# A change to a kernel

A Trainium2 kernel in raw Bass. Each change is traced through the code before it is run; then its result is given, and at the end why.

## The inputs

From the reference program:

~~~python
kernel_name = 'mk_adj_ffn_d1_adj_r2_12a894'
_drawn_inputs = setup_inputs
def setup_inputs(seed: int=0):
    np.random.seed(seed)
    _w = jnp.asarray
    def _rec_inputs():
        import jax
        import jax.numpy as jnp
        _gk = jax.random.key(seed)
        x = -0.0005207 + 1.001 * jax.random.normal(jax.random.fold_in(_gk, 1), (4096, 128), jnp.float32)
        _a = jax.random.bernoulli(jax.random.fold_in(_gk, 2), 0.00195312, (4096, 4096))
        _af = _a.astype(jnp.float32)
        adj = _af
        return (x, adj)
    x, adj = _rec_inputs()
    def _L0_gnn_setup():
        import jax, jax.numpy as jnp
        import numpy as np
        N, M, D = (4096, 4096, 128)
        GAMMA = 0.1
        NEG = -9000000000000000.0
        XAVIER_GAIN = 1.414
        key = jax.random.key(seed)
        k1, k2, k3, k4, k5 = jax.random.split(key, 5)
        input1 = jax.random.normal(k1, (N, D), dtype=jnp.float32)
        input2 = jax.random.normal(k2, (M, D), dtype=jnp.float32)
        adj = (jax.random.uniform(k3, (N, M)) < 0.004).astype(jnp.float32)
        std = XAVIER_GAIN * float(np.sqrt(2.0 / (D + 1)))
        a1 = jax.random.normal(k4, (D, 1), dtype=jnp.float32) * std
        a2 = jax.random.normal(k5, (D, 1), dtype=jnp.float32) * std
        return {'input1': input1, 'input2': input2, 'adj': adj, 'a1': a1, 'a2': a2}
    _L0_gnn_all = _L0_gnn_setup()
    _L0_gnn_in = {k: v for k, v in _L0_gnn_all.items() if k in ('input2', 'a1', 'a2')}
    del _L0_gnn_all
    def _L0_ffn_setup():
        import jax, jax.numpy as jnp
        import numpy as np
        IN_CH = 128
        OUT_CH = 128
        key = jax.random.key(seed)
        kx, kw, kb = jax.random.split(key, 3)
        x = jax.random.normal(kx, (8, 2048, IN_CH), dtype=jnp.float32)
        bound = 1.0 / np.sqrt(IN_CH)
        weight = jax.random.uniform(kw, (OUT_CH, IN_CH), dtype=jnp.float32, minval=-bound, maxval=bound)
        bias = jax.random.uniform(kb, (OUT_CH,), dtype=jnp.float32, minval=-bound, maxval=bound)
        return {'x': x, 'weight': weight, 'bias': bias}
    _L0_ffn_all = _L0_ffn_setup()
    _L0_ffn_in = {k: v for k, v in _L0_ffn_all.items() if k in ('weight', 'bias')}
    del _L0_ffn_all
    return {'x': x, 'adj': adj, 'L0_gnn_input2': _L0_gnn_in['input2'], 'L0_gnn_a1': _L0_gnn_in['a1'], 'L0_gnn_a2': _L0_gnn_in['a2'], 'L0_ffn_weight': _L0_ffn_in['weight'], 'L0_ffn_bias': _L0_ffn_in['bias']}
def setup_inputs(seed=0):
    import zlib
    import numpy as np
    out = dict(_drawn_inputs(seed))
    spreads = {}
    factors = {'L0_ffn_bias': 3.466}
    for name, (base, spread) in spreads.items():
        noise = np.random.default_rng([zlib.crc32(name.encode()), seed]).standard_normal(out[name].shape)
        drawn = base * np.exp(spread * noise) if base else spread * noise
        out[name] = jnp.asarray(drawn.astype(out[name].dtype))
    for name, factor in factors.items():
        out[name] = (out[name] * factor).astype(out[name].dtype)
    return out
~~~

## The kernel

This version passes the check below. Parts that the changes do not touch are left out, as marked.

~~~python
from contextlib import ExitStack
from math import log
import concourse.bass as bass
from concourse import mybir
ALU = mybir.AluOpType
ACT = mybir.ActivationFunctionType
AX = mybir.AxisListType
F32 = mybir.dt.float32
F16 = mybir.dt.float16
I32 = mybir.dt.int32
BF16 = mybir.dt.bfloat16
P = 128
N, M, D = 4096, 4096, 128
TILES = 2
CHUNK = TILES * P
CHUNKS = N // CHUNK
JT = M // P
QUARTERS = 4
QJ = JT // QUARTERS
BUFS = 4
WC = D + 1
EPS = 1e-5
SLOPE = 0.2
GAMMA = 0.1
WSCALE = 4096.0
LOSCALE = 2048.0
STEEP = -1e30
TINY = 1e-30
EPI = 7
PRE = 7
S2_RANGE = 17.0
RANGE_AT = CHUNKS - 2
IN2_LIMIT = 65000.0
IN2_FLOOR = 16.0
NEG = 9e15
GEN = 31
PAIRED = range(3, CHUNKS - 2)
SPREAD = 5
def gnn_ffn(nc, x, adj, in2, a_pair, w_t, bias, s1_rows, out):
    with ExitStack() as ctx:
        def sb(name, shape, dt):
            return ctx.enter_context(nc.sbuf_tensor(name, shape, dt))
        def ps(name, shape, dt):
            return ctx.enter_context(nc.psum_tensor(name, shape, dt))
        def sem(name):
            return ctx.enter_context(nc.semaphore(name))
# ... lines 47 to 61 left out
        late = sb("late", [P, 5, TILES * D], F32)
        xn = late[:, 0, :].rearrange("p (t d) -> p t d", d=D)
        xn_t = late[:, 1, :]
        x1_bias = late[:, 2, :].rearrange("p (t d) -> p t d", d=D)
        o_buf = [late[:, 3 + b, :] for b in range(2)]
        product_out = plus[0][:, :, :].rearrange("p a b -> p (a b)").bitcast(F32)
        a1_bc = sb("a1_bc", [P, D], F32)
        a2_bc = steep[:, 1, QJ - 1, :].bitcast(F32)
        bias_bc = sb("bias_bc", [P, D], F32)
        wt_sb = sb("wt_sb", [P, D], F32)
        ident = sb("ident", [P, P], F32)
        ones = sb("ones", [P, P], F32)
        neg_half = sb("neg_half", [P, TILES], F32)
        s2 = sb("s2", [P, JT], F32)
        steep_s2 = sb("steep_s2", [P, JT], F32)
        s2_max = sb("s2_max", [P, 1], F32)
        top = sb("top", [P, 1], F32)
        g_col = sb("g_col", [P, 1], F32)
        bd_arg = sb("bd_arg", [P, 2, JT], F32)
        bd = sb("bd", [P, 2, JT], F32)
        d_lifted = sb("d_lifted", [P, JT], F32)
        b_lifted = sb("b_lifted", [P, JT], F32)
        b_rest = sb("b_rest", [P, JT], F32)
        x_pre = [sb(f"x_pre{b}", [P, TILES, D], F32) for b in range(2)]
        x_res = [sb(f"x_res{b}", [P, TILES, D], F32) for b in range(2)]
        pre_st = sb("pre_st", [P, TILES, 6], F32)
        pre_mv = sb("pre_mv", [P, TILES, 2], F32)
        pre_dot = [sb(f"pre_dot{b}", [P, TILES], F32) for b in range(2)]
        pre_var = sb("pre_var", [P, TILES], F32)
        pre_rstd = [sb(f"pre_rstd{b}", [P, TILES], F32) for b in range(2)]
        pre_s1 = [sb(f"pre_s1_{b}", [P, TILES], F32) for b in range(2)]
        pre_h = sb("pre_h", [P, TILES], F32)
        ac_arg = [sb(f"ac_arg{b}", [P, 3, TILES], F32) for b in range(2)]
        ac = [sb(f"ac{b}", [P, 3, TILES], F32) for b in range(2)]
        s1_bc = [sb(f"s1_bc{b}", [P, CHUNK], F32) for b in range(2)]
        num = [sb(f"num{t}", [P, WC], F32) for t in range(TILES)]
        num2 = [sb(f"num2_{t}", [P, WC], F32) for t in range(TILES)]
        lin = [sb(f"lin{t}", [P, D], F32) for t in range(TILES)]
        lin2 = [[sb(f"lin2_{b}_{t}", [P, D], F32) for t in range(TILES)] for b in range(2)]
        zc = [sb(f"zc{t}", [P, 3], F32) for t in range(TILES)]
        deg = [[sb(f"deg{b}_{t}", [P, 1], F32) for t in range(TILES)] for b in range(2)]
        x1 = [sb(f"x1_{b}", [P, TILES, D], F32) for b in range(2)]
        post_st = sb("post_st", [P, TILES, 6], F32)
        post_mv = sb("post_mv", [P, TILES, 2], F32)
        post_var = sb("post_var", [P, TILES], F32)
        post_rstd = sb("post_rstd", [P, TILES], F32)
        in2_top = sb("in2_top", [P, QUARTERS], F32)
        range_col = sb("range_col", [P, 8], F32)
        outside = sb("outside", [1, 1], I32)
        acc_y = [ps(f"acc_y{t}", [P, 512], F32) for t in range(TILES)]
        acc_u = [ps(f"acc_u{t}", [P, 512], F32) for t in range(TILES)]
        acc_v = [ps(f"acc_v{t}", [P, 512], F32) for t in range(TILES)]
        turned = ps("turned", [P, 512], F32)
        small = ps("small", [P, 512], F32)
        xnt_ps = turned[:, 0:CHUNK]
        ffn_ps = small[:, 0:CHUNK]
        spread_ps = small[:, CHUNK:2 * CHUNK]
        a_row = late[0:1, 0, :]
        a_ps = turned[:, 0:2 * D]
        outside_ps = small[0:1, CHUNK:CHUNK + 1]
        def as_f32(buf):
            return buf[:, :, :].rearrange("p a b -> p (a b)").bitcast(F32).rearrange(
                "p (q r) -> p q r", q=2)
        halves = [as_f32(plus[0]), as_f32(plus[1])]
        gen_e = [halves[q // 2][:, q % 2, :] for q in range(QUARTERS)]
        halves_m = [as_f32(minus[0]), as_f32(minus[1])]
        gen_mask = [halves_m[q // 2][:, q % 2, :] for q in range(QUARTERS)]
        gen_in2 = weights[0][:, :].bitcast(F32).rearrange(
            "p (t d) -> p t d", d=WC)
        gen_max = weights[2][:, :].bitcast(F32)[:, 0:QUARTERS * CHUNK]
        gen_mcol = post_var
        g_ps = acc_v[1][:, 0:P]
        g_bc_ps = acc_v[1][:, P:P + 1]
        in2_landed = [sem(f"in2_landed{q}") for q in range(QUARTERS)]
        a_landed = sem("a_landed")
        a_spread = sem("a_spread")
        a_ready = sem("a_ready")
        ffn_w_landed = sem("ffn_w_landed")
        adj_landed = [[sem(f"adj_landed{b}_{q}") for q in range(QUARTERS)] for b in range(BUFS)]
        xpre_landed = [sem(f"xpre_landed{b}") for b in range(2)]
        xres_landed = [sem(f"xres_landed{b}") for b in range(2)]
        out_stored = [sem(f"out_stored{b}") for b in range(2)]
        s1_stored = [sem(f"s1_stored{b}") for b in range(2)]
        s1_spread = sem("s1_spread")
        s1_ready = sem("s1_ready")
        s1_landed = [sem(f"s1_landed{b}") for b in range(2)]
        consts_ready = sem("consts_ready")
        ident_zeroed = sem("ident_zeroed")
        waits_apart = sem("waits_apart")
        range_step = sem("range_step")
        range_ops = sem("range_ops")
        outside_summed = sem("outside_summed")
        outside_ready = sem("outside_ready")
        gen_weights = sem("gen_weights")
        gen_ones = sem("gen_ones")
        gen_loaded = sem("gen_loaded")
        gen_step = sem("gen_step")
        gen_stored = sem("gen_stored")
        wy_high = sem("wy_high")
        wy_ready = sem("wy_ready")
        s2_ready = sem("s2_ready")
        s2_signs = sem("s2_signs")
        smax_ready = sem("smax_ready")
        smax_turned = sem("smax_turned")
        top_ready = sem("top_ready")
# ... lines 167 to 191 left out
        lin_step = sem("lin_step")
        y_left = sem("y_left")
        tile_left = sem("tile_left")
        post_stats = sem("post_stats")
        post_moments = sem("post_moments")
        post_pool = sem("post_pool")
        xn_ready = sem("xn_ready")
        xn_turned = sem("xn_turned")
        xnt_ready = sem("xnt_ready")
        ffn_done = sem("ffn_done")
        x1b_ready = sem("x1b_ready")
        out_ready = sem("out_ready")
        def cols(tile):
            return slice(tile * P, (tile + 1) * P)
        def run_slots(slot):
            for c in range(CHUNKS):
                slot(c, c % BUFS)
        def landed(n, b):
            return 16 * (n // 2 + 1)
        def s1_in(n, b):
            return 16 * ((n - b) // 2 - (SPREAD - b + 1) // 2 + 1)
        def adj_in(n, f):
            return 16 * (n // BUFS + 1)
        def inner(c):
            return c >= 1
        def ahead(c, k):
            return c + k < CHUNKS
        def wait_apart(eng, signal, value):
            eng.wait_ge(signal, value)
            eng.sem_inc(waits_apart)
        def range_left(eng):
            eng.wait_ge(outside_ready, 1)
            return eng.value_load(outside[0:1, 0:1], min_val=0, max_val=P)
        block = ctx.enter_context(nc.Block())
        @block.sync
        def _(sp):
            def store_s1(n, b):
                if n < SPREAD:
                    sp.wait_ge(s1_ready, n + 1)
                    sp.dma_start(s1_rows[n:n + 1, :], s1_bc[b][0:1, :]).then_inc(s1_stored[b], 16)
                else:
                    sp.wait_ge(pre_pool, PRE * n + 3)
                    sp.dma_start(s1_rows[n].rearrange("(t p) -> p t", p=P), pre_s1[b][:, :],
                                 allow_slow_non_contiguous=True).then_inc(s1_stored[b], 16)
                    sp.wait_ge(s1_stored[b], landed(n, b))
                    sp.wait_ge(steep_done, 4 * n - 4)
                    sp.dma_start(s1_bc[b][:, :], s1_rows[n].partition_broadcast(P)).then_inc(s1_landed[b], 16)
# ... lines 239 to 249 left out
            for c in range(CHUNKS):
# ... lines 251 to 254 left out
                if c + 2 < CHUNKS:
                    sp.wait_ge(y_left, 2 * c + 2)
                    sp.dma_start(x_res[b][:, :, :], x[c + 2]).then_inc(xres_landed[b], 16)
                if c == 0:
                    sp.dma_start(wt_sb[:, :], w_t).then_inc(ffn_w_landed, 16)
                    sp.dma_start(bias_bc[:, :], bias.partition_broadcast(P)).then_inc(ffn_w_landed, 16)
                if c >= 2:
                    sp.wait_ge(out_ready, c - 1)
                    sp.dma_start(out[c - 2], o_buf[b]).then_inc(out_stored[b], 16)
                if c + 2 < CHUNKS:
                    store_s1(c + 2, b)
            sp.wait_ge(out_ready, CHUNKS - 1)
            sp.dma_start(out[CHUNKS - 2], o_buf[CHUNKS % 2]).then_inc(out_stored[CHUNKS % 2], 16)
            last = (CHUNKS - 1) % 2
            for t in range(TILES):
                sp.wait_ge(out_ready, CHUNKS + t)
                sp.dma_start(out[CHUNKS - 1][:, cols(t)], o_buf[last][:, cols(t)]).then_inc(out_stored[last], 16)
            count = range_left(sp)
            for b in range(2):
                sp.wait_ge(out_stored[b], 16 * CHUNKS // 2 + (16 if b == last else 0))
            for b in range(2):
                sp.wait_ge(s1_stored[b], 16 * CHUNKS // 2)
            with sp.If(count != 0):
                sp.dma_start(gen_in2[:, :, 0:D], in2.rearrange("p q j d -> p (q j) d")).then_inc(gen_weights, 16)
                with sp.Fori(0, CHUNKS) as n:
# ... lines 280 to 283 left out
                    sp.wait_ge(gen_step, GEN * n + GEN)
                    sp.dma_start(out[n], o_buf[0]).then_inc(gen_stored, 16)
                    wait_apart(sp, gen_stored, 16 * n + 16)
        @block.gpsimd
        def _(pool):
# ... lines 289 to 294 left out
            def load_adj(n, quarters=range(QUARTERS)):
                for q in quarters:
                    nc.gpsimd.dma_start(
                        adj_b[n % BUFS][:, q * QJ:(q + 1) * QJ, :].rearrange("p a b -> p (a b)"),
                        adj[n, q]).then_inc(adj_landed[n % BUFS][q], 16)
            def row_sums(n, b):
                wait_apart(pool, pre_moments, TILES * (n + 1))
                nc.gpsimd.tensor_scalar(pre_var[:, :], pre_mv[:, :, 1], EPS, None,
                                        ALU.add).then_inc(pre_pool, 1)
                pool.wait_ge(pre_pool, PRE * n + 1)
                nc.gpsimd.tensor_tensor(pre_rstd[b][:, :], pre_var[:, :], neg_half[:, :],
# ... lines 306 to 315 left out
            def factors(n, b, first):
# ... lines 317 to 319 left out
                nc.gpsimd.tensor_scalar(pre_h[:, :], pre_s1[b][:, :], g_col[:, 0:1], None,
                                        ALU.add).then_inc(pre_pool, 1)
                wait_apart(pool, pre_pool, PRE * n + 4)
                nc.gpsimd.tensor_scalar(ac_arg[b][:, 0, :], pre_h[:, :], 1.0 - SLOPE, 0.0,
# ... lines 324 to 327 left out
                nc.gpsimd.tensor_scalar(ac_arg[b][:, 1, :], ac_arg[b][:, 0, :], -log(LOSCALE), None,
                                        ALU.add).then_inc(pre_pool, 1)
            def post(n, b):
                wait_apart(pool, post_moments, TILES * (n + 1))
                nc.gpsimd.tensor_scalar(post_var[:, :], post_mv[:, :, 1], EPS, None,
                                        ALU.add).then_inc(post_pool, 1)
                pool.wait_ge(post_pool, 2 * n + 1)
                nc.gpsimd.tensor_tensor(post_rstd[:, :], post_var[:, :], neg_half[:, :],
                                        ALU.pow).then_inc(post_pool, 1)
                if not inner(n):
                    pool.wait_ge(ffn_w_landed, 32)
                else:
                    pool.wait_ge(out_ready, n)
                for t in range(TILES):
                    last_add = nc.gpsimd.tensor_tensor(x1_bias[:, t, :], x1[b][:, t, :], bias_bc[:, :], ALU.add)
                last_add.then_inc(x1b_ready, 1)
            def factor_columns():
# ... lines 345 to 353 left out
                nc.gpsimd.tensor_tensor(b_rest[:, :], b_lifted[:, :], w_u[:, :, 0, D],
                                        ALU.subtract).then_inc(lifted, 1)
                nc.gpsimd.tensor_tensor(w_v[:, :, 1, D], d_lifted[:, :], w_v[:, :, 0, D],
                                        ALU.subtract).then_inc(factor_cols, 1)
                pool.wait_ge(lifted, 5)
                nc.gpsimd.tensor_scalar(w_u[:, :, 1, D], b_rest[:, :], LOSCALE, 1.0, ALU.mult, ALU.mult)\
# ... lines 360 to 383 left out
            def last_rstd(n, t):
                wait_apart(pool, post_moments, TILES * n + t + 1)
                nc.gpsimd.tensor_scalar(post_var[:, t:t + 1], post_mv[:, t, 1:2], EPS, None,
                                        ALU.add).then_inc(post_pool, 1)
                pool.wait_ge(post_pool, 2 * n + 2 * t + 1)
                nc.gpsimd.tensor_tensor(post_rstd[:, t:t + 1], post_var[:, t:t + 1], neg_half[:, t:t + 1],
                                        ALU.pow).then_inc(post_pool, 1)
            def last_bias(n, t, b):
                wait_apart(pool, epi_step, EPI * (2 * n + t) + EPI)
                nc.gpsimd.tensor_tensor(x1_bias[:, t, :], x1[b][:, t, :], bias_bc[:, :], ALU.add)\
                    .then_inc(x1b_ready, 1)
            last = CHUNKS - 1
            last_rstd(last, 0)
            pool.wait_ge(out_ready, last)
            last_bias(last, 0, last % 2)
            last_bias(last, 1, last % 2)
            last_rstd(last, 1)
            with pool.If(range_left(pool) != 0):
                with pool.Fori(0, CHUNKS) as n:
                    wait_apart(pool, gen_step, GEN * n + 23)
                    nc.gpsimd.tensor_scalar(post_var[:, :], post_mv[:, :, 1], EPS, None,
                                            ALU.add).then_inc(gen_step, 1)
                    pool.wait_ge(gen_step, GEN * n + 24)
                    nc.gpsimd.tensor_tensor(post_rstd[:, :], post_var[:, :], neg_half[:, :],
                                            ALU.pow).then_inc(gen_step, 1)
        @block.scalar
        def _(act):
            def sign_tests(n, q, b):
                h = q % 2
                if q >= 2 or n >= 1:
                    act.wait_ge(plus_ready, 4 * n + q - 1)
                for k in range(QJ):
                    jt = q * QJ + k
                    ins = nc.scalar.activation(steep[:, h, k, :], s1_bc[b][:, :], ACT.Relu,
                                               bias=steep_s2[:, jt:jt + 1], scale=STEEP)
                ins.then_inc(steep_done, 1)
            def exps(n, b):
                act.wait_ge(pre_pool, PRE * (n + 1))
                if n >= 2:
                    act.wait_ge(tile_left, 2 * n - 2)
                nc.scalar.activation(ac[b][:, :, :], ac_arg[b][:, :, :], ACT.Exp).then_inc(ac_ready, 1)
            def numerator(n, t, b):
                act.wait_ge(u_done, 2 * n + t + 1)
                act.wait_ge(ac_ready, n + 1)
                nc.scalar.activation(num[t][:, :], acc_u[t][:, 0:WC], ACT.Copy,
                                     scale=ac[b][:, 0, t:t + 1]).then_inc(num_ready, 1)
            def copy_spread(n, b):
                act.wait_ge(s1_spread, n + 1)
                if n >= 2:
                    act.wait_ge(steep_done, 4 * n - 4)
                    act.wait_ge(plus_ready, 4 * n - 4)
                    act.wait_ge(s1_stored[b], landed(n, b) - 16)
                nc.scalar.activation(s1_bc[b][:, :], spread_ps, ACT.Copy).then_inc(s1_ready, 1)
            def copy_turned(n):
                act.wait_ge(xn_turned, n + 1)
                if inner(n):
                    act.wait_ge(ffn_done, n)
                nc.scalar.activation(xn_t, xnt_ps, ACT.Copy).then_inc(xnt_ready, 1)
            act.wait_ge(a_spread, 1)
            nc.scalar.activation(a1_bc[:, :], a_ps[:, 0:D], ACT.Copy).then_inc(a_ready, 1)
# ... lines 444 to 448 left out
            def high_u(q):
                act.wait_ge(u_val, q + 1)
                nc.scalar.activation(w_u[:, q * QJ:(q + 1) * QJ, 0, 0:D], val_u[q % 2], ACT.Copy,
                                     scale=1.0 / LOSCALE).then_inc(u_high, 1)
            def high_v(q):
                act.wait_ge(v_val, q + 1)
                nc.scalar.activation(w_v[:, q * QJ:(q + 1) * QJ, 0, 0:D], val_v[q % 2], ACT.Copy,
                                     scale=WSCALE).then_inc(v_high, 1)
            def value_v(q):
                if q >= 2:
                    act.wait_ge(v_low, q - 1)
                for k in range(QJ):
                    jt = q * QJ + k
                    ins = nc.scalar.activation(val_v[q % 2][:, k, :], in2_f[:, jt, :], ACT.Copy,
                                               scale=bd[:, 1, jt:jt + 1])
                ins.then_inc(v_val, 1)
# ... lines 465 to 484 left out
                def prepare(q):
                    if ahead(c, 1):
                        if q == 0 and c + 1 < SPREAD:
                            act.wait_ge(s1_ready, c + 2)
                        elif q == 0:
                            act.wait_ge(s1_landed[1 - b], s1_in(c + 1, 1 - b))
                        sign_tests(c + 1, q, 1 - b)
# ... lines 492 to 511 left out
            for t in range(TILES):
                act.wait_ge(xn_turned, CHUNKS + t)
                if t == 0:
                    act.wait_ge(ffn_done, CHUNKS - 1)
                nc.scalar.activation(xn_t[:, cols(t)], xnt_ps[:, cols(t)], ACT.Copy).then_inc(xnt_ready, 1)
            with act.If(range_left(act) != 0):
                with act.Fori(0, CHUNKS) as n:
# ... lines 519 to 523 left out
        def _(pe):
            def turn(n):
                pe.wait_ge(xn_ready, n + 1)
                if inner(n):
                    pe.wait_ge(xnt_ready, n)
                for t in range(TILES):
                    ins = nc.tensor.transpose(xnt_ps[:, cols(t)], xn[:, t, :], ident[:, :])
                ins.then_inc(xn_turned, 1)
            def spread(n, b):
                pe.wait_ge(pre_pool, PRE * n + 3)
                if n >= 1:
                    pe.wait_ge(s1_ready, n)
                if n >= 4:
                    pe.wait_ge(out_ready, n - 3)
                for t in range(TILES):
                    ins = nc.tensor.matmul(spread_ps[:, cols(t)], pre_s1[b][:, t:t + 1].to_broadcast([P, P]),
                                           ident[:, :], start=True, stop=True)
                ins.then_inc(s1_spread, 1)
            def linear(n):
                pe.wait_ge(xnt_ready, n + 1)
                pe.wait_ge(s1_ready, min(n + 4, SPREAD))
                if inner(n):
                    pe.wait_ge(out_ready, n)
                if n == RANGE_AT:
                    pe.wait_ge(range_step, 5)
# ... lines 549 to 554 left out
            def quarter(acc, left, right, t, q, width=2 * WC):
                for jt in range(q * QJ, (q + 1) * QJ):
                    ins = nc.tensor.matmul(acc[:, 0:width], left[:, jt, cols(t)],
                                           right[:, jt, :, :].rearrange("p a b -> p (a b)")[:, 0:width],
                                           start=(jt == 0), stop=(jt == JT - 1))
                return ins
            def pair(acc, left, right, q, width=2 * WC):
                ends = [None] * TILES
                for jt in range(q * QJ, (q + 1) * QJ):
                    for t in range(TILES):
                        ends[t] = nc.tensor.matmul(acc[t][:, 0:width], left[:, jt, cols(t)],
                                                   right[:, jt, :, :].rearrange("p a b -> p (a b)")[:, 0:width],
                                                   start=(jt == 0), stop=(jt == JT - 1))
                return ends
            def product(acc, left, right, t, ready, c):
                for q in range(QUARTERS):
                    if t == 0:
                        pe.wait_ge(ready, 4 * c + q + 1)
                    ins = quarter(acc, left, right, t, q)
                return ins
            pe.wait_ge(consts_ready, 1)
            pe.wait_ge(a_landed, 16)
            nc.tensor.matmul(a_ps, ones[0:1, :], a_row, start=True, stop=True).then_inc(a_spread, 1)
            spread(0, 0)
            pe.wait_ge(smax_ready, 1)
            nc.tensor.transpose(g_ps[0:1, :], s2_max[:, :], ident[:, :]).then_inc(smax_turned, 1)
            pe.wait_ge(top_ready, 1)
            nc.tensor.matmul(g_bc_ps, ones[0:1, :], top[0:1, :], start=True, stop=True).then_inc(top_spread, 1)
            def y_product(n, t, f):
                pe.wait_ge(y_left, 2 * n + t - 1)
                for q in range(QUARTERS):
                    if t == 0:
                        pe.wait_ge(adj_landed[f][q], adj_in(n, f))
                    ins = quarter(acc_y[t], adj_b[f], w_y, t, q, WC + D)
                ins.then_inc(y_done, 1)
            def masked_pair(acc, left, right, ready, signal, c):
                for q in range(QUARTERS):
                    pe.wait_ge(ready, 4 * c + q + 1)
                    ends = pair(acc, left, right, q)
                for ins in ends:
                    ins.then_inc(signal, 1)
            def y_pair(n, f):
                pe.wait_ge(y_left, 2 * n)
                for q in range(QUARTERS):
                    pe.wait_ge(adj_landed[f][q], adj_in(n, f))
                    ends = pair(acc_y, adj_b[f], w_y, q, WC + D)
                for ins in ends:
                    ins.then_inc(y_done, 1)
            def y_quarter(n, q):
                if n and q == 0:
                    pe.wait_ge(y_left, 2 * n)
                pe.wait_ge(adj_landed[n][q], 16)
                ends = pair(acc_y, adj_b[n], w_y, q, WC + D)
                if q == QUARTERS - 1:
                    for ins in ends:
                        ins.then_inc(y_done, 1)
# ... lines 611 to 647 left out
            def slot(c, f):
# ... lines 649 to 658 left out
                    linear(c - 1)
                    for q in range(QUARTERS - 1):
                        quarter(acc_v[1], minus[b], w_v, 1, q)
                    turn_tile(0)
                    quarter(acc_v[1], minus[b], w_v, 1, QUARTERS - 1).then_inc(tile_done, 1)
                    return
                if c == 1:
                    for q in range(QUARTERS):
                        masked_quarter(1, q)
                    spread(3, 1)
                    pe.wait_ge(ffn_w_landed, 32)
                    turn(0)
                elif c in PAIRED:
                    pe.wait_ge(tile_left, 2 * c)
                    masked_pair(acc_u, plus[b], w_u, plus_ready, u_done, c)
                    if c + 2 < SPREAD:
                        spread(c + 2, b)
                    turn(c - 1)
                    masked_pair(acc_v, minus[b], w_v, minus_ready, tile_done, c)
                    y_pair(c + 2, (f + 2) % BUFS)
                    linear(c - 1)
                    return
                else:
                    for t in range(TILES):
                        pe.wait_ge(tile_left, 2 * c + t - 1)
                        product(acc_u[t], plus[b], w_u, t, plus_ready, c).then_inc(u_done, 1)
                        if t == 1:
                            if c + 2 < SPREAD:
                                spread(c + 2, b)
                            turn(c - 1)
                        product(acc_v[t], minus[b], w_v, t, minus_ready, c).then_inc(tile_done, 1)
                if ahead(c, 2):
                    y_product(c + 2, 0, (f + 2) % BUFS)
                linear(c - 1)
                if ahead(c, 2):
                    y_product(c + 2, 1, (f + 2) % BUFS)
            def turn_tile(t):
                pe.wait_ge(xn_ready, CHUNKS + t)
                if t == 0:
                    pe.wait_ge(xnt_ready, CHUNKS - 1)
                nc.tensor.transpose(xnt_ps[:, cols(t)], xn[:, t, :], ident[:, :]).then_inc(xn_turned, 1)
            def linear_tile(t):
                pe.wait_ge(xnt_ready, CHUNKS + t)
                if t == 0:
                    pe.wait_ge(out_ready, CHUNKS - 1)
                nc.tensor.matmul(ffn_ps[:, cols(t)], xn_t[:, cols(t)], wt_sb[:, :],
                                 start=True, stop=True).then_inc(ffn_done, 1)
            run_slots(slot)
            linear_tile(0)
            turn_tile(1)
            linear_tile(1)
            with pe.If(range_left(pe) != 0):
                pe.wait_ge(gen_ones, 1)
                with pe.Fori(0, CHUNKS) as n:
                    pe.wait_ge(gen_step, GEN * n + 8)
                    for t in range(TILES):
                        ins = nc.tensor.transpose(turned[:, cols(t)], gen_max[:, cols(t)], ident[:, :])
                    ins.then_inc(gen_step, 1)
                    pe.wait_ge(gen_step, GEN * n + 11)
                    nc.tensor.matmul(small[:, 0:CHUNK], ones[:, :], late[:, 0, :],
                                     start=True, stop=True).then_inc(gen_step, 1)
                    pe.wait_ge(gen_step, GEN * n + 15)
                    for acc, left in ((acc_u, gen_e), (acc_y, [stage[:, q, :] for q in range(QUARTERS)])):
                        for t in range(TILES):
                            for jt in range(JT):
                                k = (jt % QJ) * CHUNK + t * P
                                ins = nc.tensor.matmul(acc[t][:, 0:WC], left[jt // QJ][:, k:k + P],
                                                       gen_in2[:, jt, :], start=(jt == 0), stop=(jt == JT - 1))
                    ins.then_inc(gen_step, 1)
                    pe.wait_ge(gen_step, GEN * n + 26)
                    for t in range(TILES):
                        ins = nc.tensor.transpose(xnt_ps[:, cols(t)], xn[:, t, :], ident[:, :])
                    ins.then_inc(gen_step, 1)
                    pe.wait_ge(gen_step, GEN * n + 28)
                    for t in range(TILES):
                        ins = nc.tensor.matmul(ffn_ps[:, cols(t)], xn_t[:, cols(t)], wt_sb[:, :],
                                               start=True, stop=True)
                    ins.then_inc(gen_step, 1)
        @block.vector
        def _(dve):
            def pre_start(n, b):
                dve.wait_ge(xpre_landed[b], landed(n, b))
                if inner(n):
                    dve.wait_ge(pre_pool, PRE * n)
                for t in range(TILES):
                    nc.vector.bn_stats(pre_st[:, t, :], x_pre[b][:, t, :]).then_inc(pre_stats, 1)
                wait_apart(dve, pre_stats, TILES * (n + 1))
                for t in range(TILES):
                    nc.vector.bn_aggr(pre_mv[:, t, :], pre_st[:, t, :]).then_inc(pre_moments, 1)
                if not inner(n):
                    dve.wait_ge(a_ready, 1)
                for t in range(TILES):
                    dve.wait_ge(pre_moments, TILES * n + t + 1)
                    ins = nc.vector.scalar_tensor_tensor(
                        out=x_pre[b][:, t, :], in0=x_pre[b][:, t, :], scalar=pre_mv[:, t, 0:1], in1=a1_bc[:, :],
                        op0=ALU.subtract, op1=ALU.mult, accum_out=pre_dot[b][:, t:t + 1])
                ins.then_inc(pre_scaled, 1)
            def masks(n, q, b, f):
                qs = slice(q * QJ, (q + 1) * QJ)
                dve.wait_ge(adj_landed[f][q], adj_in(n, f))
                dve.wait_ge(steep_done, 4 * n + q + 1)
                nc.vector.tensor_tensor(plus[b][:, qs, :], adj_b[f][:, qs, :], steep[:, q % 2, :, :],
                                        ALU.is_gt).then_inc(plus_ready, 1)
                dve.wait_ge(plus_ready, 4 * n + q + 1)
                nc.vector.tensor_tensor(minus[b][:, qs, :], adj_b[f][:, qs, :], plus[b][:, qs, :],
                                        ALU.subtract).then_inc(minus_ready, 1)
            def linear_part(n, t, b):
                g = 2 * n + t
# ... lines 767 to 770 left out
                if n >= 2:
                    dve.wait_ge(tile_left, g - 3)
                nc.vector.scalar_tensor_tensor(out=lin[t][:, :], in0=acc_y[t][:, 0:D], scalar=y_scale,
                                               in1=x_res[b][:, t, :], op0=ALU.mult,
                                               op1=ALU.add).then_inc(lin_step, 1)
                nc.vector.tensor_scalar(deg[b][t][:, :], acc_y[t][:, D:WC], GAMMA, None,
                                        ALU.mult).then_inc(lin_step, 1)
                dve.wait_ge(lin_step, 2 * g + 2)
                nc.vector.scalar_tensor_tensor(out=lin2[b][t][:, :], in0=acc_y[t][:, WC:WC + D], scalar=y_scale,
                                               in1=lin[t][:, :], op0=ALU.mult,
                                               op1=ALU.add).then_inc(y_left, 1)
            def epilogue(n, t, b):
                g = 2 * n + t
                def after(step):
                    dve.wait_ge(epi_step, EPI * g + step)
                dve.wait_ge(num_ready, g + 1)
                nc.vector.scalar_tensor_tensor(out=num2[t][:, :], in0=acc_u[t][:, WC:2 * WC],
                                               scalar=ac[b][:, 1, t:t + 1], in1=num[t][:, :],
                                               op0=ALU.mult, op1=ALU.add).then_inc(epi_step, 1)
                after(1)
                dve.wait_ge(tile_done, g + 1)
                nc.vector.scalar_tensor_tensor(out=num[t][:, :], in0=acc_v[t][:, 0:WC],
                                               scalar=ac[b][:, 2, t:t + 1], in1=num2[t][:, :],
                                               op0=ALU.mult, op1=ALU.add).then_inc(epi_step, 1)
                after(2)
                nc.vector.scalar_tensor_tensor(out=num2[t][:, :], in0=acc_v[t][:, WC:2 * WC],
                                               scalar=ac[b][:, 2, t:t + 1], in1=num[t][:, :],
                                               op0=ALU.mult, op1=ALU.add).then_inc(epi_step, 1)
                after(3)
                nc.vector.tensor_scalar(zc[t][:, 0:1], num2[t][:, D:WC], TINY, None, ALU.max).then_inc(epi_step, 1)
                after(4)
                nc.vector.reciprocal(zc[t][:, 1:2], zc[t][:, 0:1]).then_inc(epi_step, 1)
                after(5)
                nc.vector.tensor_tensor(zc[t][:, 2:3], zc[t][:, 1:2], deg[b][t][:, :], ALU.mult).then_inc(epi_step, 1)
                after(6)
                dve.wait_ge(y_left, g + 1)
                nc.vector.scalar_tensor_tensor(out=x1[b][:, t, :], in0=num2[t][:, 0:D], scalar=zc[t][:, 2:3],
                                               in1=lin2[b][t][:, :], op0=ALU.mult, op1=ALU.add)\
                    .then_inc(epi_step, 1)
                after(7)
                nc.vector.bn_stats(post_st[:, t, :], x1[b][:, t, :]).then_inc(tile_left, 1)
            def post_start(n):
                if inner(n):
                    wait_apart(dve, post_pool, 2 * n)
                wait_apart(dve, tile_left, 2 * n + 2)
                for t in range(TILES):
                    nc.vector.bn_aggr(post_mv[:, t, :], post_st[:, t, :]).then_inc(post_moments, 1)
            def post_end(n, b):
                dve.wait_ge(post_pool, 2 * n + 2)
                dve.wait_ge(post_moments, 2 * n + 2)
                if inner(n):
                    dve.wait_ge(xn_turned, n)
                for t in range(TILES):
                    ins = nc.vector.tensor_scalar(xn[:, t, :], x1[b][:, t, :], post_mv[:, t, 0:1],
                                                  post_rstd[:, t:t + 1], ALU.subtract, ALU.mult)
                ins.then_inc(xn_ready, 1)
            def finish(n, b):
                dve.wait_ge(ffn_done, n + 1)
                dve.wait_ge(x1b_ready, n + 1)
                if n >= 2:
                    dve.wait_ge(out_stored[b], 16 * (n // 2))
                if n == RANGE_AT:
                    dve.wait_ge(outside_summed, 1)
                    nc.vector.tensor_copy(outside[:, :], outside_ps).then_inc(outside_ready, 1)
                nc.vector.tensor_tensor(o_buf[b], ffn_ps, late[:, 2, :],
                                        ALU.add).then_inc(out_ready, 1)
            def range_check(q):
                nc.vector.tensor_reduce(in2_top[:, q:q + 1], w_y[:, q * QJ:(q + 1) * QJ, 0, 0:D], AX.XY, ALU.max,
# ... lines 839 to 873 left out
            def low_y(q):
                qs = slice(q * QJ, (q + 1) * QJ)
                dve.wait_ge(wy_high, q + 1)
                nc.vector.scalar_tensor_tensor(out=w_y[:, qs, 1, 0:D], in0=in2_f[:, qs, :], scalar=WSCALE,
                                               in1=w_y[:, qs, 0, 0:D], op0=ALU.mult,
                                               op1=ALU.subtract).then_inc(wy_ready, 1)
            def value_u(q):
                qs = slice(q * QJ, (q + 1) * QJ)
                if q >= 2:
                    dve.wait_ge(u_low, q - 1)
                nc.vector.scalar_tensor_tensor(
                    out=val_u[q % 2], in0=in2_f[:, qs, :], scalar=WSCALE * LOSCALE,
                    in1=bd[:, 0, qs].unsqueeze(2).to_broadcast([P, QJ, D]),
                    op0=ALU.mult, op1=ALU.mult).then_inc(u_val, 1)
            def low_u(q):
                qs = slice(q * QJ, (q + 1) * QJ)
                dve.wait_ge(u_high, q + 1)
                dve.wait_ge(u_val, q + 1)
                nc.vector.scalar_tensor_tensor(out=w_u[:, qs, 1, 0:D], in0=w_u[:, qs, 0, 0:D], scalar=-LOSCALE,
                                               in1=val_u[q % 2], op0=ALU.mult, op1=ALU.add).then_inc(u_low, 1)
            def low_v(q):
                qs = slice(q * QJ, (q + 1) * QJ)
                dve.wait_ge(v_high, q + 1)
                dve.wait_ge(v_val, q + 1)
                nc.vector.scalar_tensor_tensor(out=w_v[:, qs, 1, 0:D], in0=val_v[q % 2], scalar=WSCALE,
                                               in1=w_v[:, qs, 0, 0:D], op0=ALU.mult,
                                               op1=ALU.subtract).then_inc(v_low, 1)
            dve.wait_ge(s2_ready, QUARTERS)
            nc.vector.tensor_reduce(s2_max[:, :], s2[:, :], AX.X, ALU.max).then_inc(smax_ready, 1)
            nc.vector.tensor_scalar(steep_s2[:, QJ:JT], s2[:, QJ:JT], STEEP, None, ALU.mult).then_inc(s2_signs, 1)
            low_y(0)
            dve.wait_ge(smax_turned, 1)
            nc.vector.tensor_reduce(top[0:1, :], g_ps[0:1, :], AX.X, ALU.max).then_inc(top_ready, 1)
            dve.wait_ge(top_spread, 1)
            nc.vector.tensor_copy(g_col[:, :], g_bc_ps).then_inc(g_ready, 1)
            dve.wait_ge(g_ready, 1)
            nc.vector.tensor_scalar(bd_arg[:, 0, :], s2[:, :], g_col[:, 0:1], None,
                                    ALU.subtract).then_inc(bd_arg_ready, 1)
            nc.vector.tensor_scalar(bd_arg[:, 1, :], s2[:, :], g_col[:, 0:1], SLOPE,
                                    ALU.subtract, ALU.mult).then_inc(bd_arg_ready, 1)
            low_y(1)
            low_y(2)
            dve.wait_ge(bd_ready, 1)
            value_u(0)
            low_y(3)
            for q in range(QUARTERS):
                low_u(q)
                low_v(q)
                if q < QUARTERS - 1:
                    value_u(q + 1)
                if q == 0:
                    for t in range(TILES):
                        linear_part(0, t, 0)
                masks(0, q, 0, 0)
                if q == 0:
                    pre_start(1, 1)
                if q == 1:
                    for t in range(TILES):
                        linear_part(1, t, 1)
            def slot(c, f):
                b = f % 2
                if inner(c):
                    if ahead(c, 1):
                        for t in range(TILES):
                            linear_part(c + 1, t, 1 - b)
                    if c >= 2:
                        finish(c - 2, b)
                    post_end(c - 1, 1 - b)
                if ahead(c, 2):
                    pre_start(c + 2, b)
                if c >= RANGE_AT - QUARTERS and c < RANGE_AT:
                    range_check(c - RANGE_AT + QUARTERS)
                if not ahead(c, 1):
                    epilogue(c, 0, b)
                    last_moments(c, 0)
                    last_normal(c, 0, b)
                    finish(c - 1, 1 - b)
                    epilogue(c, 1, b)
                    last_moments(c, 1)
                    last_finish(c, 0, b)
                    last_normal(c, 1, b)
                    last_finish(c, 1, b)
                    return
                if not inner(c):
                    dve.wait_ge(u_low, QUARTERS)
                    dve.wait_ge(v_low, QUARTERS)
                order = [0, "first", "second", 1, 2, 3] if c == 0 else \
                    [0, 1, 2, "first", "second", 3] if c in PAIRED else \
                    [0, 1, "first", 2, 3, "second"]
                for step in order:
                    if step == "first":
                        epilogue(c, 0, b)
                    elif step == "second":
                        epilogue(c, 1, b)
                    elif ahead(c, 1):
                        masks(c + 1, step, 1 - b, (f + 1) % BUFS)
                post_start(c)
            def last_moments(n, t):
                if t == 0:
                    wait_apart(dve, post_pool, 2 * n)
                wait_apart(dve, tile_left, 2 * n + t + 1)
                nc.vector.bn_aggr(post_mv[:, t, :], post_st[:, t, :]).then_inc(post_moments, 1)
            def last_normal(n, t, b):
                dve.wait_ge(post_pool, 2 * n + 2 * t + 2)
                dve.wait_ge(post_moments, 2 * n + t + 1)
                if t == 0:
                    dve.wait_ge(xn_turned, n)
                nc.vector.tensor_scalar(xn[:, t, :], x1[b][:, t, :], post_mv[:, t, 0:1],
                                        post_rstd[:, t:t + 1], ALU.subtract, ALU.mult).then_inc(xn_ready, 1)
            def last_finish(n, t, b):
                dve.wait_ge(ffn_done, n + t + 1)
                dve.wait_ge(x1b_ready, n + t + 1)
                if t == 0:
                    dve.wait_ge(out_stored[b], 16 * (n // 2))
                nc.vector.tensor_tensor(o_buf[b][:, cols(t)], ffn_ps[:, cols(t)], x1_bias[:, t, :],
                                        ALU.add).then_inc(out_ready, 1)
            run_slots(slot)
            with dve.If(range_left(dve) != 0):
                dve.wait_ge(gen_weights, 16)
                nc.vector.memset(gen_in2[:, :, D:WC], 1.0).then_inc(gen_ones, 1)
                with dve.Fori(0, CHUNKS) as n:
                    quarters = range(QUARTERS)
                    def after(step):
                        dve.wait_ge(gen_step, GEN * n + step)
                    dve.wait_ge(gen_loaded, 16 * 6 * n + 16 * 6)
                    for jt in range(JT):
                        k = (jt % QJ) * CHUNK
                        ins = nc.vector.tensor_scalar(gen_e[jt // QJ][:, k:k + CHUNK], s1_bc[0][:, :],
                                                      s2[:, jt:jt + 1], None, ALU.add)
                    ins.then_inc(gen_step, 1)
                    after(1)
                    for q in quarters:
                        ins = nc.vector.scalar_tensor_tensor(out=gen_e[q], in0=gen_e[q], scalar=SLOPE, in1=gen_e[q],
                                                             op0=ALU.mult, op1=ALU.max)
                    ins.then_inc(gen_step, 1)
                    after(2)
                    for q in quarters:
                        ins = nc.vector.tensor_tensor(gen_e[q], gen_e[q], stage[:, q, :], ALU.mult)
                    ins.then_inc(gen_step, 1)
                    after(3)
                    for q in quarters:
                        ins = nc.vector.tensor_scalar(gen_mask[q], stage[:, q, :], NEG, NEG,
                                                      ALU.mult, ALU.subtract)
                    ins.then_inc(gen_step, 1)
                    after(4)
                    for q in quarters:
                        ins = nc.vector.tensor_tensor(gen_e[q], gen_e[q], gen_mask[q], ALU.add)
                    ins.then_inc(gen_step, 1)
                    after(5)
                    for q in quarters:
                        ins = nc.vector.tensor_reduce(gen_max[:, q * CHUNK:(q + 1) * CHUNK],
                                                      gen_e[q].rearrange("p (j i) -> p i j", j=QJ), AX.X, ALU.max)
                    ins.then_inc(gen_step, 1)
                    after(6)
                    nc.vector.tensor_tensor(gen_max[:, 0:2 * CHUNK], gen_max[:, 0:2 * CHUNK],
                                            gen_max[:, 2 * CHUNK:4 * CHUNK], ALU.max).then_inc(gen_step, 1)
                    after(7)
                    nc.vector.tensor_tensor(gen_max[:, 0:CHUNK], gen_max[:, 0:CHUNK],
                                            gen_max[:, CHUNK:2 * CHUNK], ALU.max).then_inc(gen_step, 1)
                    after(9)
                    nc.vector.tensor_reduce(gen_mcol[:, :], turned[:, 0:CHUNK].rearrange("p (t j) -> p t j", j=P),
                                            AX.X, ALU.max).then_inc(gen_step, 1)
                    after(10)
                    for t in range(TILES):
                        ins = nc.vector.tensor_scalar(xn[:, t, :], ident[:, :], gen_mcol[:, t:t + 1], None, ALU.mult)
                    ins.then_inc(gen_step, 1)
                    after(12)
                    nc.vector.tensor_copy(s1_bc[1][:, :], small[:, 0:CHUNK]).then_inc(gen_step, 1)
                    after(13)
                    for q in quarters:
                        e = gen_e[q].rearrange("p (j i) -> p j i", j=QJ)
                        ins = nc.vector.tensor_tensor(e, e, s1_bc[1][:, :].unsqueeze(1).to_broadcast([P, QJ, CHUNK]),
                                                      ALU.subtract)
                    ins.then_inc(gen_step, 1)
                    after(16)
# ... lines 1049 to 1051 left out
                    for t in range(TILES):
                        ins = nc.vector.tensor_scalar(zc[t][:, 1:2], acc_y[t][:, D:WC], GAMMA, None, ALU.mult)
                    ins.then_inc(gen_step, 1)
                    after(18)
# ... lines 1056 to 1058 left out
                    for t in range(TILES):
                        ins = nc.vector.scalar_tensor_tensor(out=lin[t][:, :], in0=acc_y[t][:, 0:D],
                                                             scalar=1.0 - GAMMA, in1=x_res[0][:, t, :],
                                                             op0=ALU.mult, op1=ALU.add)
                    ins.then_inc(gen_step, 1)
                    after(20)
# ... lines 1065 to 1082 left out
                    after(27)
                    nc.vector.tensor_copy(xn_t, xnt_ps).then_inc(gen_step, 1)
                    after(29)
                    for t in range(TILES):
# ... lines 1087 to 1089 left out
                    nc.vector.tensor_tensor(o_buf[0], ffn_ps, late[:, 2, :],
                                            ALU.add).then_inc(gen_step, 1)
def kernel(x, adj, L0_gnn_input2, L0_gnn_a1, L0_gnn_a2, L0_ffn_weight, L0_ffn_bias):
    import numpy as np
# ... lines 1094 to 1107 left out
    aps = [nc.dram_tensor(name, a.shape, F32, kind="ExternalInput").ap() for name, a in arrays.items()]
    s1_rows = nc.dram_tensor("s1_rows", (CHUNKS, CHUNK), F32, kind="Internal").ap()
    out = nc.dram_tensor("out", (CHUNKS, P, TILES * D), F32, kind="ExternalOutput").ap()
# ... lines 1111 to 1114 left out
~~~

## The check

Each version is built for the chip and then run in the instruction-level simulator with its race detector on. The run must end, and the outputs must be finite and agree with the reference within bounds. A version can fail by a data race, a semaphore race, a deadlock, NaN or inf, wrong values, a read of memory that it has not written, or a refusal by the build. The simulator fills memory that was never written with NaN and refuses most reads of bytes that still belong to an earlier tile.

## Change 1, to the kernel above

~~~diff
--- before.py
+++ after.py
@@ -946,12 +946,12 @@
                 if not ahead(c, 1):
                     epilogue(c, 0, b)
                     last_moments(c, 0)
-                    last_normal(c, 0, b)
+                    last_centre(c, 0, b)
                     finish(c - 1, 1 - b)
                     epilogue(c, 1, b)
                     last_moments(c, 1)
+                    last_centre(c, 1, b)
                     last_finish(c, 0, b)
-                    last_normal(c, 1, b)
                     last_finish(c, 1, b)
                     return
                 if not inner(c):
@@ -973,20 +973,21 @@
                     wait_apart(dve, post_pool, 2 * n)
                 wait_apart(dve, tile_left, 2 * n + t + 1)
                 nc.vector.bn_aggr(post_mv[:, t, :], post_st[:, t, :]).then_inc(post_moments, 1)
-            def last_normal(n, t, b):
-                dve.wait_ge(post_pool, 2 * n + 2 * t + 2)
+            def last_centre(n, t, b):
                 dve.wait_ge(post_moments, 2 * n + t + 1)
                 if t == 0:
                     dve.wait_ge(xn_turned, n)
-                nc.vector.tensor_scalar(xn[:, t, :], x1[b][:, t, :], post_mv[:, t, 0:1],
-                                        post_rstd[:, t:t + 1], ALU.subtract, ALU.mult).then_inc(xn_ready, 1)
+                nc.vector.tensor_scalar(xn[:, t, :], x1[b][:, t, :], post_mv[:, t, 0:1], None,
+                                        ALU.subtract).then_inc(xn_ready, 1)
             def last_finish(n, t, b):
                 dve.wait_ge(ffn_done, n + t + 1)
                 dve.wait_ge(x1b_ready, n + t + 1)
                 if t == 0:
                     dve.wait_ge(out_stored[b], 16 * (n // 2))
-                nc.vector.tensor_tensor(o_buf[b][:, cols(t)], ffn_ps[:, cols(t)], x1_bias[:, t, :],
-                                        ALU.add).then_inc(out_ready, 1)
+                dve.wait_ge(post_pool, 2 * n + 2 * t + 2)
+                nc.vector.scalar_tensor_tensor(out=o_buf[b][:, cols(t)], in0=ffn_ps[:, cols(t)],
+                                               scalar=post_rstd[:, t:t + 1], in1=x1_bias[:, t, :],
+                                               op0=ALU.mult, op1=ALU.add).then_inc(out_ready, 1)
             run_slots(slot)
             with dve.If(range_left(dve) != 0):
                 dve.wait_ge(gen_weights, 16)
~~~

### Trace

1. The diff, in order.
   - In the last slot (c = 15), `last_normal(c, 0, b)` becomes `last_centre(c, 0, b)` in the same place.
   - `last_centre(c, 1, b)` now stands before `last_finish(c, 0, b)`, where `last_normal(c, 1, b)` stood after it.
   - `last_centre` drops the wait on `post_pool` and the multiply by `post_rstd`. It reads x1 and `post_mv`, writes `xn[:, t, :]` and increments `xn_ready`.
   - `last_finish` gains the wait `post_pool >= 2n+2t+2` and becomes a `scalar_tensor_tensor` over `ffn_ps` (bank `small`), `post_rstd` and `x1_bias`, writing `o_buf`.

2. Arithmetic. `linear_tile` computes `xn_t[:, cols(t)]` transposed times `wt_sb`, so partition p of the output is row p of the tile. The scale `post_rstd[:, t:t+1]` is one value per row. It therefore commutes with the product over features: `rstd * ((x1 - mean) @ W) + x1_bias` equals the old result but for rounding. The inputs stay finite and the product is fp32. The values agree.

3. Operand legality. The new `scalar_tensor_tensor` has one PSUM tensor (`ffn_ps`), a [P, 1] fp32 scalar in SBUF, an SBUF tensor `in1` and an SBUF output. A VectorE instruction may take one tensor from PSUM, and all operands start at partition 0. Apart from the scalar, `linear_part` has the same mix with `acc_y` and `x_res`. The `tensor_scalar` with None as its second scalar matches the form of `s2` times `STEEP`. Both are allowed.

4. `post_pool` counts. `post(n)` adds 2 for each of n = 0..14, giving 30. `last_rstd(15, 0)` brings 31 and 32, and `last_rstd(15, 1)` brings 33 and 34. The new waits are 32 for t = 0 and 34 for t = 1, each reached by the `pow` that writes the `post_rstd` column read. Can the move make a cycle? `last_rstd(15, 1)` needs `post_moments` 32, which `last_moments(15, 1)` issues before either finish and without a `post_pool` wait. `last_bias(15, 0)` needs `epi_step` 7·30+7 = 217 and `last_bias(15, 1)` needs 224, both from epilogues that DVE runs earlier. `out_ready` 15 comes from `finish(14)`, also earlier. No cycle arises here.

5. Buffers of the dropped wait. Does `last_centre(15, 0)` still have its data? It waits `post_moments >= 31`, the `bn_aggr` that writes `post_mv[:, 0, :]`. For t = 1 the wait is 32. The `xn` bytes were last read by `turn(14)`, and `xn_turned >= 15` at t = 0 covers both tiles. Pool reads `post_mv[:, t, 1:2]`, while DVE only reads column 0 of that tile, and the `bn_aggr` for tile 1 touches other bytes. `post_rstd[:, 1:2]` is written by Pool while DVE may read column 0, again separate bytes. These close.

6. `xn_ready` counts. `post_end` gives 15 for n = 0..14, `last_centre` gives 16 and 17. `turn_tile(0)` waits 16 and `turn_tile(1)` waits 17. PE reaches `turn_tile(0)` inside its slot 15, before the last quarter of `acc_v[1]`, so `tile_done` 32 still arrives for `epilogue(15, 1)`. The counts are met.

7. Bank `turned`. PE order after the slots is `linear_tile(0)`, `turn_tile(1)`, `linear_tile(1)`. `linear_tile(0)` waits `xnt_ready >= 16`, which ACT raises after copying the first half of `xnt_ps`. `turn_tile(1)` is behind it on the same queue, so its write to the second half follows ACT's read of that bank. In turn ACT's second copy waits `xn_turned >= 17`. This bank stays ordered without the DVE order.

8. Bank `small`. `ffn_ps = small[:, 0:CHUNK]`, with tile 0 in columns 0..127 and tile 1 in 128..255. That is 1 KiB of one 2 KiB bank, on all 128 partitions. Is DVE's read of tile 0 in `last_finish(15, 0)` ordered with PE's write of tile 1 in `linear_tile(1)`?
   - In the old order, `last_finish(15, 0)` preceded `last_normal(15, 1)` on VectorE. `turn_tile(1)` needs `xn_ready` 17 from that later instruction, then ACT copies, then `linear_tile(1)` needs `xnt_ready` 17. The PE write thus came after the DVE read.
   - In the new order, `xn_ready` 17 is raised by `last_centre(15, 1)`, issued before `last_finish(15, 0)`. DVE then waits `ffn_done >= 16`, `x1b_ready >= 16`, `out_stored` and `post_pool >= 32`, and reads.

9. Does some other wait restore it? `linear_tile(1)` waits only `pe.wait_ge(xnt_ready, CHUNKS + t)`, that is 17. Its `out_ready` wait stands under `if t == 0`, asks for 15, and refers to `finish(14)`. ACT's second copy waits only `xn_turned >= 17`, since its `ffn_done` wait is also under t == 0. `turn_tile(1)` waits only `xn_ready >= 17`. No one on this path waits `out_ready >= 16`, the increment that ends the read. Only SP waits it, for the store. In the reverse direction, `last_finish(15, 0)` waits `ffn_done >= 16`, which `linear_tile(0)` satisfies alone, so the read need not follow `linear_tile(1)` either.

10. The interleaving. `linear_tile(0)` completes and raises `ffn_done` to 16. DVE starts reading columns 0..127 of `small`, if Pool has already supplied `post_pool` 32 and `x1b_ready` 16. PE meanwhile runs `turn_tile(1)`, ACT copies, and PE writes columns 128..255. A delay in DVE's start puts its read on top of the write. The columns are disjoint, but the Trainium skill's page on PSUM says the hazard goes by bank and 32-partition quadrant, not by address: a TensorE write together with a VectorE read there raises `PSUM_COLLISION`, even at disjoint columns. All four quadrants are shared. The printed code elsewhere orders this bank in the same way: `spread` waits `out_ready >= n-3` though `spread_ps` and `ffn_ps` are disjoint columns, and `linear` waits `s1_ready` before it writes next to `spread_ps`.

11. Remaining places. `last_finish(15, 1)` waits `ffn_done >= 17`, so its read follows `linear_tile(1)`, and nothing on PE writes `small` afterwards outside the guarded branch. SP's stores wait `out_ready` 16 and 17, in the unchanged finish order. The guarded branch's DVE use of `post_var` as `gen_mcol` comes after `last_finish(15, 1)`, which has waited for `post_pool` 34. `linear`, `slot` of PE and `factors` are partly left out, but the tail functions that decide step 9 are printed whole.

12. Weighing. Values, operands, counts and progress hold. The one fault is the lost order between the read of `ffn_ps` tile 0 by VectorE and the write of tile 1 by TensorE in the same bank. It is missing on every schedule as an ordering, although the overlap in time depends on delays. A detector that compares only bytes, or only actual overlap in time, would let it through. The forecast is a reported PSUM bank conflict between `last_finish(15, 0)` and `linear_tile(1)`.

Verdict before the run: it fails with a data race (chance of passing: 14 in 100).

### Result

The version failed with a data race.

~~~text
PsumBankConflict: PSUM bank conflict (core 0): PE WRITE(small) and the earlier DVE READ(small) both use PSUM bank 7, partitions 0-31, and nothing orders them: the earlier instruction is DVE instruction #758 and engine PE is only synchronized with DVE instructions through #757.
Prior Instruction I-7089 : DVE TensorScalarPtr wait:S[post_pool]>=32 out=[dt.float32@late_set+1024:[[1280, 128], [1, 128]]] in=[dt.float32@small_set:[[512, 128], [1, 128]], dt.float32@post_rstd_set:[[2, 128], [1, 1]], dt.float32@late_set+512:[[1280, 128], [1, 128]]] op0=AluOpType.mult reverse0=False op1=AluOpType.add reverse1=False apply_transpose=False is_tensor_scalar_addr=False is_scalar_tensor_tensor=True is_tensor_tensor_scan=False negate_second_output=False  update:S[out_ready]++1
Current Instruction I-5273 :  PE Matmult wait:S[xnt_ready]>=17 out=[dt.float32@small_set+128:[[512, 128], [1, 128]]] in=[dt.float32@wt_sb_set:[[128, 128], [1, 128]], dt.float32@late_set+384:[[1280, 128], [1, 128]]] start_tensor_calc=True stop_tensor_calc=True tile_size=(128, 128) tile_position=(0, 0)  update:S[ffn_done]++1
~~~

## Trying a fix

Steps 8 to 10 found this fault: DVE instruction #758 is `last_finish(15, 0)`, reading `small` after `post_pool` 32, and the PE Matmult waiting only for `xnt_ready` 17 is `linear_tile(1)`. The repair must make PE wait for `out_ready` 16.

~~~diff
--- before.py
+++ after.py
@@ -700,6 +700,5 @@
             def linear_tile(t):
                 pe.wait_ge(xnt_ready, CHUNKS + t)
-                if t == 0:
-                    pe.wait_ge(out_ready, CHUNKS - 1)
+                pe.wait_ge(out_ready, CHUNKS - 1 + t)
                 nc.tensor.matmul(ffn_ps[:, cols(t)], xn_t[:, cols(t)], wt_sb[:, :],
                                  start=True, stop=True).then_inc(ffn_done, 1)
~~~

For t = 1 the wait is 16: fifteen increments from `finish`, then one from `last_finish(15, 0)`, whose read of `small` therefore ends before `linear_tile(1)` writes. For t = 0 it stays 15. The added wait closes no cycle, since `last_finish(15, 0)` needs only `ffn_done` 16 from `linear_tile(0)` and `post_pool` 32 and `x1b_ready` 16 from Pool. A hidden fault in the tail is the small remaining risk. Chance of passing: 93 in 100.

The patched version passed the check.

The run confirms that the patch cures the fault in the simulator; the patched version was not run on a chip. The forecast's "needs only" is false: `last_finish(15, 0)` also has `dve.wait_ge(out_stored[b], 16 * (n // 2))`, that is 112, met without `linear_tile(1)`. The patch gives up the overlap of `linear_tile(1)` with that read. Putting `last_centre(c, 1, b)` after `last_finish(c, 0, b)` would also order them, so the try's "must make PE wait" is too strong.

## Why change 1 failed

The Trainium skill's page on PSUM gives the rule: two engines may not touch one bank and 32-partition quadrant at once, whatever the columns. Before the change, DVE's queue order protected these lines: the read came before `last_normal(c, 1, b)`, whose `xn_ready` released PE's path to the write.

On a chip an actual overlap raises `PSUM_COLLISION`, and the read can return wrong data. Whether the timing overlaps there is not run.

The trace in hindsight. Steps 8 and 9 decided it: the first found that `xn_ready` 17 now precedes the read, the second that no printed wait on PE's or ACT's path asks for `out_ready` 16. Step 10 supplied the bank rule for disjoint columns.

The failing run settles step 12's doubt: the checker reports by bank and missing order, not only by bytes or overlap in time. The patched version's pass agrees with step 2 on the values and step 4 on progress.

Step 4's tally for `post(n)` with n = 0..14 rests on Pool lines left out. Step 5's `turn(14)` rests partly on the left-out part of PE's `slot`, and the `linear_part` comparison in step 3 on an unprinted `y_scale`.

To carry over. When an instruction that releases another engine is moved ahead of a PSUM read or write, trace the released chain to the other engines' next reads and writes of that bank and quadrant. Check that some wait still puts each after the moved-past access, even when the columns are disjoint.
